# A change to a kernel

A Trainium2 kernel in raw Bass. Each change is traced through the code before it is run; then its result is given, and at the end why.

## The inputs

From the reference program:

~~~python
kernel_name = 'mk_decoder_postln_d1_seqx_r8_a974d6'
~~~

The reference program's inputs, by name, type and shape:

~~~text
x: float32 [4, 256, 256]
ctx_1024: float32 [4, 256, 128]
L0_attn_Wq: float32 [256, 256]
L0_attn_Wk: float32 [256, 256]
L0_attn_Wv: float32 [256, 256]
L0_attn_Wb: float32 [256, 16]
L0_attn_o_norm_weight: float32 [16]
L0_attn_Wo: float32 [256, 256]
L0_xattn_in_proj_w: float32 [256, 128]
L0_xattn_conv_w: float32 [256, 4]
L0_xattn_conv_b: float32 [256]
L0_xattn_x_proj_w: float32 [40, 256]
L0_xattn_dt_proj_w: float32 [256, 8]
L0_xattn_dt_proj_b: float32 [256]
L0_xattn_A_log: float32 [256, 16]
L0_xattn_D: float32 [256]
L0_ffn_shared_w1: float32 [2, 256, 176]
L0_ffn_shared_b1: float32 [2, 176]
L0_ffn_shared_w2: float32 [2, 176, 256]
L0_ffn_shared_b2: float32 [2, 256]
L0_ffn_routed_w1: float32 [16, 256, 176]
L0_ffn_routed_b1: float32 [16, 176]
L0_ffn_routed_w2: float32 [16, 176, 256]
L0_ffn_routed_b2: float32 [16, 256]
L0_ffn_centroids: float32 [16, 256]
L0_ffn_bias: float32 [16]
~~~

## The kernel

This version passes the check below. Parts that the changes do not touch are left out, as marked.

~~~python
from contextlib import ExitStack
import concourse.bass as bass
from concourse import mybir
F32 = mybir.dt.float32
BF16 = mybir.dt.bfloat16
F32R = mybir.dt.float32r
ALU = mybir.AluOpType
ACT = mybir.ActivationFunctionType
AX_X = mybir.AxisListType.X
P = 128
B, L, D = 4, 256, 256
T = B * L
KT = D // P
H, DH = 16, 16
HH = P // DH
C = 16
NC = L // C
W3 = 3 * C
CH = NC // 2
CLO = 2
BL = 2 * L
GB = 2
GT_ = GB * L
NG = B // GB
# ... lines 25 to 27 left out
NE, NSH, KR, DFF = 16, 2, 4, 176
NX = NE + NSH
FT = -(-NX * DFF // P)
FP = FT * P
EPS = 1e-5
# ... lines 33 to 50 stand in the diff
    return range((c - PU_FROM) * NC // steps, (c + 1 - PU_FROM) * NC // steps)
NITER = NG * DS
MID = 2
# ... lines 54 to 56 left out
NEEDS = {"gate": {("lnorm", 0), ("lnorm", 1), ("y_out", 0)}, "gates0": {("y_out", NG - 1)}}
# ... lines 58 to 61 left out
def order():
    chains = {x: [(n, b, pe, late) for b in range(x, B, 2) for n, pe, late in ATTENTION] for x in range(2)}
    chains[0] = chains[0][PRELUDE:]
    chains["ssm"] = [(n, 0, pe, late) for n, pe, late in SSM_START] + [s for i in range(NITER) for s in
                     [("pre", i, .5, 0), ("scan", i, .5, 0), ("add", i, 0, SSM_PERIOD)] + [("y_out", i // DS, 0, 4)] * (i % DS == DS - 1)]
    chains["mid"] = [(n, 0, pe, late) for n, pe, late in MIDDLE]
    ready = {0: 0, 1: SECOND, "ssm": 0, "mid": 0}
    done, steps, now = set(), [], 0
# ... lines 70 to 128 left out
    for n, _, _ in ATTENTION[:PRELUDE]:
# ... lines 130 to 149 left out
def decoder_layer(nc, x_tok_d, x_t_d, ctx_t_d, wqkvb_d, onorm_d, wo_d, inproj_d, convw_d, convb_d, xproj_d,
# ... lines 151 to 156 left out
    with ExitStack() as ctx:
        def sb(name, shape, dt=F32):
            return ctx.enter_context(nc.sbuf_tensor(name, shape, dt))
        def sem(name):
            return ctx.enter_context(nc.semaphore(name))
        def sems(name, n=2):
            return [sem(f"{name}{i}") for i in range(n)]
# ... lines 164 to 168 left out
        wo = sb("wo", [P, 2, D])
        onorm = sb("onorm", [P, 1])
        const = sb("const", [P, C_ALL])
# ... lines 172 to 180 left out
        qke = [sb(f"qke{x}", [P, 2, NC, W3]) for x in range(2)]
        vkp = [sb(f"vkp{x}", [P, 2, NC, W3]) for x in range(2)]
        beta_kc = [sb(f"beta_kc{x}", [P, BL]) for x in range(2)]
        at_g = [sb(f"at_g{x}", [P, BL]) for x in range(2)]
        tt_s = [sb(f"tt_s{x}", [P, BL]) for x in range(2)]
# ... lines 186 to 197 left out
        gsum = sb("gsum", [P, 4])
        g96 = sb("g96", [P, 4, 96])
        lmask = sb("lmask", [P, NE * NE])
# ... lines 201 to 207 stand in the diff
        du = sb_of_layer("du", [P, 2, T])
        delta = sb_of_layer("delta", [P, 2, T])
        u = sb_of_layer("u", [P, 2, T])
        wqkvb = sb_of_layer("wqkvb", [P, KT, 3 * D + H])
# ... lines 212 to 218 stand in the diff
        w2 = sb_of_layer("w2", [P, FT, D])
        b2 = sb_of_layer("b2", [NX, D])
        layer.close()
        spare = (half_blocks - FT * D - D) // D
        w1_lo = sb_of_layer("w1_lo", [P, KT, FP], F32R)
        sb_of_layer("pad_c0", [P, half_blocks - KT * FP])
        w2_lo = sb_of_layer("w2_lo", [P, FT, D], F32R)
        sb_of_layer("pad_c1", [P, half_blocks - FT * D - spare * D])
        w2_hi_a = sb_of_layer("w2_hi_a", [P, spare, D], F32R)
        w1_hi = sb_of_layer("w1_hi", [P, KT, FP], F32R)
        beside = (8 * GT_ + 6 * GT_ + 2 * GT_ - KT * FP) // D
        w2_hi_b = sb_of_layer("w2_hi_b", [P, beside, D], F32R)
        x_hl0 = sb_of_layer("x_hl0", [P, 2, KT, GT_], F32R)
        w2_hi_d = sb_of_layer("w2_hi_d", [P, 2 * T // D, D], F32R)
        x_hl1 = sb_of_layer("x_hl1", [P, 2, KT, GT_], F32R)
        left = FT - spare - beside - 2 * T // D
        w2_hi_c = sb_of_layer("w2_hi_c", [P, left, D], F32R)
        sb_of_layer("pad_c2", [P, KT * (3 * D + H) - left * D])
        hg_hi = [sb_of_layer(f"hg_hi{x}", [P, GT_], F32R) for x in range(2)]
        hg_lo = [sb_of_layer(f"hg_lo{x}", [P, GT_], F32R) for x in range(2)]
# ... lines 239 to 242 left out
        def w2_hi(ft):
            at, place = [r for r in w2_runs if r[0] <= ft][-1]
            return place[:, ft - at, :]
        ident = const[:, C_ID:C_ID + P]
        blk = const[:, C_BLK:C_BLK + P]
# ... lines 248 to 253 stand in the diff
        ctxT = arena_s[:, 2 * B * LP:2 * B * LP + T]
        dA = arena_s[:, 0:4 * GT_].rearrange("p (k n) -> p k n", k=2)
        dBu = arena_s[:, 4 * GT_:8 * GT_].rearrange("p (k n) -> p k n", k=2)
# ... lines 257 to 265 left out
        def hcn(t):
            return t.rearrange("p (h c n) -> p h c n", h=2, c=NC)
# ... lines 268 to 278 left out
        s_ld_w1 = sem("s_ld_w1")
        s_ld_w2 = sems("s_ld_w2_", len(w2_runs))
# ... lines 281 to 288 left out
        s_full = sems("s_full", 8)
        s_free = sems("s_free", 8)
# ... lines 291 to 306 left out
        s_bcopy = sem("s_bcopy")
        s_dbu = sem("s_dbu")
        s_cc = sem("s_cc")
# ... lines 310 to 316 stand in the diff
        s_bdram = sems("s_bdram")
        s_binst = sems("s_binst")
        s_v = sems("s_v")
        s_sq = sems("s_sq")
        s_clamp = sems("s_clamp")
# ... lines 322 to 328 stand in the diff
        s_kc = sems("s_kc")
        s_vc = sems("s_vc")
        s_tt = sems("s_tt")
# ... lines 332 to 338 stand in the diff
        s_ocopy = sems("s_ocopy")
        s_or = sems("s_or")
        s_on = sems("s_on")
        s_var = sems("s_var", 3)
        s_rstd = sems("s_rstd", 3)
        s_x2 = sems("s_x2_", B)
# ... lines 345 to 363 left out
        def _(sp):
            def load(dst, src, s):
                sp.dma_start(dst, src).then_inc(s, 16)
# ... lines 367 to 374 left out
            load(const[:, :], const_d, s_ld_c)
# ... lines 376 to 380 left out
            load(wo[:, :, :], wo_d.rearrange("(k p) n -> p k n", p=P), s_ld_att)
            def read(key):
                b_, n = turns[key]
                sp.wait_ge(s_full[b_], n + 1)
# ... lines 385 to 401 stand in the diff
                    sp.dma_start(binst[x][:, :], scr_b[b].rearrange("h (i e) -> (h i) e", i=16)).then_inc(s_binst[x], 16)
                if name == "move_a":
                    sp.wait_ge(s_at[x], 4 * (n + 1))
                    sp.dma_start(scr_a[b], at_g[x][:, :]).then_inc(s_adram[x], 16)
                    sp.wait_ge(s_adram[x], 16 * (n + 1))
# ... lines 407 to 414 stand in the diff
                    sp.wait_ge(s_tdram[x], 16 * (n + 1))
# ... lines 416 to 434 stand in the diff
                    load(sel[:, :], sel_d, s_ld_w1)
            for name, which in STEPS:
                step(name, which)
            read(("O", B - 1))
            for n, (at, place) in enumerate(w2_runs):
                tiles = slice(at, at + place.shape[1])
                load(w2[:, tiles, :], w2_d.rearrange("(f p) d -> p f d", p=P)[:, tiles, :], s_ld_w2[n])
            load(b2[:, :], b2_d, s_ld_b2)
            for n in range(8):
                sp.wait_ge(s_last, n + 1)
                sp.dma_start(out_d[P * n:P * (n + 1), :], xres[:, n, :]).then_inc(s_out, 16)
            sp.wait_ge(s_out, 16 * 8)
# ... lines 447 to 455 stand in the diff
            pool.dma_start(cent[:, :, :], cent_d.rearrange("(k p) e -> p k e", p=P)).then_inc(s_ld_small, 16)
            pool.dma_start(ebias[:, :], ebias_d.rearrange("(a e) -> a e", a=1).partition_broadcast(P)).then_inc(s_ld_small, 16)
            pool.wait_ge(s_du, 2)
            for i in range(NITER):
# ... lines 460 to 463 left out
                pool.tensor_tensor(dBu[:, i % 2, :].rearrange("p (e t) -> p e t", e=2), du[:, :, GT_ * th:GT_ * th + GT_],
                                   bsb[:, i % 2, :].unsqueeze(1).broadcast_to([P, 2, GT_]), ALU.mult).then_inc(s_dbu, 1)
            pool.wait_ge(s_yout, 2 * NG)
            pool.wait_ge(s_ld_w1, LD_W1)
            for kt in range(KT):
                pool.wait_ge(s_w1hi, kt + 1)
                pool.tensor_tensor(w1_lo[:, kt, :], w1[:, kt, :], w1_hi[:, kt, :], ALU.subtract).then_inc(s_w1lo, 1)
            def split_w2(runs):
                for n in runs:
                    at, place = w2_runs[n]
                    part = slice(at, at + place.shape[1])
                    pool.wait_ge(s_w2hi, n + 1)
                    pool.tensor_tensor(w2_lo[:, part, :], w2[:, part, :], place, ALU.subtract).then_inc(s_w2lo, 1)
            split_w2(W2_SPLITS[-1])
            for th in range(NG):
                for ft in range(FT):
                    i = FT * th + ft
                    pool.wait_ge(s_hghi, i + 1)
                    pool.tensor_tensor(hg_lo[i % 2][:, :], hrel[:, i % 2, :], hg_hi[i % 2][:, :], ALU.subtract).then_inc(s_hglo, 1)
# ... lines 483 to 485 left out
        def _(pe):
# ... lines 487 to 491 left out
            def filled(key, mm):
                mm.then_inc(s_full[turns[key][0]], 1)
# ... lines 494 to 500 left out
            def dt_rows():
                pe.wait_ge(s_u, 2)
                for th in range(NG):
                    k = ("xdbl", th)
                    o = fill(k)
                    for et in range(2):
                        mm = pe.matmul(o[0:104, :], xproj[:, et, :], u[:, et, GT_ * th:GT_ * th + GT_],
# ... lines 508 to 515 left out
            def broadcast_b(i):
# ... lines 517 to 519 left out
                pe.matmul(bank_b[:, :], eye3[:, n:n + 1].broadcast_to([96, P]), stk[:, GT_ * th:GT_ * th + GT_],
                          start=True, stop=True).then_inc(s_bb, 1)
            def broadcast_c(i):
                th, n = divmod(i, DS)
                if i:
# ... lines 525 to 532 stand in the diff
                if name in ("v", "b", "k", "q"):
                    if (name, b) == ("k", 0):
# ... lines 535 to 539 left out
                    for half in range(2):
                        to = o[:, :].rearrange("p (c w j) -> p w c j", c=NC, w=2)[:, half, :, :] if name == "v" \
                            else o[:, L * half:L * half + L]
                        for kt in range(KT):
                            if name == "b":
                                w = wb16[:, kt, P * half:P * half + P]
                            else:
                                at = {"q": 0, "k": D, "v": 2 * D}[name] + P * half
                                w = wqkvb[:, kt, at:at + P]
                            mm = pe.matmul(to, w, xT[:, kt, cols], start=(kt == 0), stop=(kt == KT - 1))
                    filled(k, mm)
# ... lines 551 to 553 left out
                    pe.wait_ge(s_sq[x], 2 * n + (name == "ssq") + 1)
                    filled(k, pe.matmul(o[:, :], blk, sq[x][:, :], start=True, stop=True))
# ... lines 556 to 628 stand in the diff
                    k = (name, b)
                    o = fill(k)
                    pe.wait_ge(s_osq[x], n + 1)
                    filled(k, pe.matmul(o[:, :], blk, sq[x][:, :], start=True, stop=True))
                if name == "wo":
# ... lines 634 to 638 left out
                    for tt in range(2):
                        for half in range(2):
                            at = L * half + P * tt
                            mm = pe.matmul(o[:, D * tt:D * tt + D], tmp_o[x][:, at:at + P], wo[:, half, :], start=(half == 0), stop=(half == 1))
                    filled(k, mm)
            def y_rows(th):
                for bb in range(GB):
# ... lines 646 to 648 left out
                    for lt in range(2):
                        for et in range(2):
                            at = GT_ * th + L * bb + P * lt
                            mm = pe.transpose(o[:, D * lt + P * et:D * lt + P * et + P], u[:, et, at:at + P], ident)
                    filled(k, mm)
            def x3_columns(th):
                for n in range(2):
# ... lines 656 to 658 left out
                    for kt in range(KT):
                        for lt in range(2):
                            at = L * kt + P * lt
                            mm = pe.transpose(o[:, at:at + P], xres[:, 4 * th + 2 * n + lt, P * kt:P * kt + P], ident)
                    filled(k, mm)
            def gates(th, part):
                if part == 0:
# ... lines 666 to 670 left out
                    for tt in range(4):
                        for kt in range(KT):
                            mm = pe.matmul(o[:, NE * tt:NE * tt + NE], xT[:, kt, GT_ * th + P * tt:GT_ * th + P * tt + P],
                                           cent[:, kt, :], start=(kt == 0), stop=(kt == KT - 1))
                    filled(k, mm)
                if part == GATE_PARTS - 2:
# ... lines 677 to 679 left out
                    for tt in range(4):
                        mm = pe.transpose(o[0:96, P * tt:P * tt + P], g96[:, tt, :], ident)
                    filled(k, mm)
            def experts(th):
                def hidden(ft):
# ... lines 685 to 690 left out
                    for kt in range(KT):
# ... lines 692 to 694 left out
                        mm = pe.matmul(o[:, :], w_lo, x_hl[th][:, 0, kt, :], start=False, stop=(kt == KT - 1))
# ... lines 696 to 701 left out
                def outputs(ft):
                    if th == 0:
                        pe.wait_ge(s_w2lo, sum(ft >= at for at, _ in w2_runs))
# ... lines 705 to 713 left out
                    for tt in range(4):
                        o = bank_y[tt // 2][:, D * (tt % 2):D * (tt % 2) + D]
                        mm = pe.matmul(o, hg_lo[i % 2][:, P * tt:P * tt + P], w_hi, start=False, stop=False, skip_group_check=True)
                    mm.then_inc(s_hguse, 1)
# ... lines 718 to 731 left out
                for tt in range(4):
                    o = bank_y[tt // 2][:, D * (tt % 2):D * (tt % 2) + D]
                    pe.matmul(o, gT[th][0:NX, P * tt:P * tt + P], b2[:, :], start=False, stop=True,
                              skip_group_check=True).then_inc(s_yacc, 1)
# ... lines 736 to 765 left out
        def _(act):
# ... lines 767 to 777 left out
            def signal(ins, s, count, key):
                ins.then_inc(s, 1)
                act.wait_ge(s, count)
                free(key)
            def prelude():
# ... lines 783 to 797 left out
                for th in range(NG):
                    o = take(("xdbl", th))
                    act.activation(dtlo[96:96 + DR, GT_ * th:GT_ * th + GT_], o[96:96 + DR, :], ACT.Copy).then_inc(s_dtlo, 1)
            def softplus(et):
# ... lines 802 to 810 left out
                link(act.activation(sp_z, sp_l, ACT.Exp, scale=-1.0))
                link(act.activation(sp_w, sp_z, ACT.Identity, bias=bias_col(BI_ONE)))
                act.activation(sp_l, sp_w, ACT.Ln).then_inc(s_sp, 1)
            def copy_b(i):
# ... lines 815 to 817 left out
                act.activation(bsb[:, i % 2, :], bank_b[:, :], ACT.Copy).then_inc(s_bcopy, 1)
            def decays(i):
                th, n = divmod(i, DS)
                if i >= 2:
                    act.wait_ge(s_scan, i - 1)
                for et in range(2):
# ... lines 824 to 829 stand in the diff
                if name == "v":
                    if n:
                        act.wait_ge(s_on[x], n)
                    signal(act.activation(v_w[x][:, :], take(k)[:, :], ACT.Silu),
                           s_v[x], n + 1, k)
                if name == "b":
                    signal(act.activation(beta_kc[x][:, :], take(k)[:, :], ACT.Sigmoid),
# ... lines 837 to 843 left out
                if name in ("ssk", "ssq"):
                    act.wait_ge(s_clamp[x], 2 * n + 1 + (name == "ssq"))
                    r = tmp_o[x][:, :]
# ... lines 847 to 872 stand in the diff
                    k = ("H", b)
                    act.wait_ge(s_rec[x], NREC * n + c)
                    o = hcn(bank[turns[k][0]][:, :])[:, :, c, :]
                    act.activation(hcn(tt_s[x][:, :])[:, :, c + 1, :], o, ACT.Copy).then_inc(s_s[x], 1)
# ... lines 877 to 882 stand in the diff
                    act.activation(sq[x][:, :], o[:, :], ACT.Square).then_inc(s_osq[x], 1)
                    link(act.activation(tmp_o[x][:, :], o[:, :], ACT.Copy))
                    act.nop().then_inc(s_ocopy[x], 1)
                    free(k)
                if name == "ms":
                    r = v_w[x][:, :]
                    link(act.activation(r, take(k)[:, :], ACT.Ln, scale=1.0 / DH, bias=bias_col(BI_EPS)))
                    free(k)
# ... lines 891 to 897 stand in the diff
                        act.activation(w1_hi[:, kt, :], w1[:, kt, :], ACT.Copy).then_inc(s_w1hi, 1)
            norms = [0] * 3
            def rstd(g):
# ... lines 901 to 903 left out
                act.activation(ln_r[g][:, :], ln_r[g][:, :], ACT.Exp, scale=-0.5).then_inc(s_rstd[g], 1)
# ... lines 905 to 911 left out
            def x3_columns(th):
                for n in range(2):
                    k = ("x3T", th, n)
                    o = take(k)[:, :].rearrange("p (k t) -> p k t", k=KT)
                    at = GT_ * th + L * n
                    signal(act.activation(xT[:, :, at:at + L], o, ACT.Copy),
                           s_x3T, 2 * th + n + 1, k)
            def split_x3(th):
                if th == 0:
                    act.wait_ge(s_gstk, 1)
                act.activation(x_hl[th][:, 0, :, :], xT[:, :, GT_ * th:GT_ * th + GT_], ACT.Copy).then_inc(s_xhi, 1)
            def gates(th, part):
# ... lines 924 to 931 left out
                if part == GATE_PARTS - 2:
                    act.activation(gT[th], take(("gT", th))[0:32, :], ACT.Copy).then_inc(s_gT, 1)
            def split_w2(runs):
                for n in runs:
                    at, place = w2_runs[n]
                    act.wait_ge(s_ld_w2[n], 16)
                    act.activation(place, w2[:, at:at + place.shape[1], :], ACT.Copy).then_inc(s_w2hi, 1)
# ... lines 939 to 988 left out
        def _(dve):
# ... lines 990 to 1000 left out
            def signal(ins, s, count, key):
                ins.then_inc(s, 1)
                dve.wait_ge(s, count)
                free(key)
# ... lines 1005 to 1019 left out
            def norm_apply(g, first, tiles, done):
                dve.wait_ge(s_rstd[g], norms[g])
                for tt in range(tiles):
                    dve.tensor_scalar(xres[:, first + tt, :], xres[:, first + tt, :], ln_mv[g][:, tt, 0:1],
                                      ln_r[g][:, tt:tt + 1], ALU.subtract, ALU.mult).then_inc(done, 1)
            def prelude():
                dve.wait_ge(s_ld_ssm, LD_SSM)
                dve.wait_ge(s_pad, 1)
                for et in range(2):
# ... lines 1029 to 1031 left out
                    for k in range(1, DC):
                        ins = dve.scalar_tensor_tensor(out=v, in0=xpad[:, et, :, k:k + L], scalar=convw[:, et, k:k + 1],
# ... lines 1034 to 1046 left out
                for x in range(2):
                    dve.tensor_copy(qke[x][:, :, :, 2 * C:W3].rearrange("p h c n -> p (h c) n"),
                                    eye16.unsqueeze(1).broadcast_to([P, 2 * NC, C])).then_inc(s_eye, 1)
# ... lines 1050 to 1068 left out
            def softplus(et):
# ... lines 1070 to 1076 left out
                dve.tensor_tensor(du[:, et, :], delta[:, et, :], u[:, et, :], ALU.mult).then_inc(s_du, 1)
# ... lines 1078 to 1087 left out
            def add_states(i):
# ... lines 1089 to 1096 left out
                else:
                    link(dve.tensor_tensor(ysum, ysum, hC, ALU.add))
            def y_out(th):
                if th == 0:
                    dve.wait_ge(s_ld_small, 80)
                c_ = slice(GT_ * th, GT_ * th + GT_)
                for et in range(2):
                    dve.scalar_tensor_tensor(out=u[:, et, c_], in0=u[:, et, c_], scalar=dskip[:, et:et + 1],
                                             in1=ysum[:, GT_ * et:GT_ * et + GT_], op0=ALU.mult, op1=ALU.add).then_inc(s_yout, 1)
            def solve(b, rows):
                x, n = b % 2, b // 2
                a_t = at_g[x][:, :].rearrange("p (s c t) -> p s c t", s=C, c=CLO)
                t_t = tt_s[x][:, :].rearrange("p (j c t) -> p j c t", j=C, c=CLO)
# ... lines 1110 to 1116 stand in the diff
                            if c < CLO - 1:
                                link(ins)
                        link(ins)
# ... lines 1120 to 1122 left out
                    a = a_t[:, 0:t, :, t].rearrange("p s c -> p c s").unsqueeze(2).broadcast_to([P, CLO, t, t])
                    link(dve.tensor_tensor(prod, a, t_t[:, 0:t, :, 0:t].rearrange("p j c s -> p c j s"), ALU.mult))
                    link(dve.tensor_reduce(t_t[:, 0:t, :, t].rearrange("p j c -> p c j"), prod, AX_X, ALU.add, negate=True))
                    if t == C - 1:
                        dve.wait_ge(s_binst[x], 16 * (n + 1))
                        bt = binst[x][:, :].rearrange("p (c j) -> p j c", c=CLO).unsqueeze(3).broadcast_to([P, C, CLO, C])
                        link(dve.tensor_tensor(t_t, t_t, bt, ALU.mult))
                        dve.nop().then_inc(s_tt[x], 1)
            def step(name, b):
                x, n = b % 2, b // 2
                k = (name, b)
                if name == "v":
                    dve.wait_ge(s_v[x], n + 1)
                    dve.transpose(vkp[x][:, :, :, 0:C].rearrange("p h c n -> p c h n"),
                                  v_w[x][:, :].rearrange("p (c h n) -> p c h n", c=NC, h=2)).then_inc(s_vc[x], 1)
                if name in ("ssk", "ssq"):
# ... lines 1139 to 1141 left out
                    signal(dve.tensor_scalar(r, o[:, :], 1e-24, None, ALU.max),
                           s_clamp[x], w + 1, k)
                    dve.wait_ge(s_rs[x], w + 1)
                    k = (name[2], b)
                    o = take(k)
                    if name == "ssq":
# ... lines 1148 to 1154 stand in the diff
                        link(dve.tensor_tensor(qke[x][:, :, :, C:2 * C], hcn(k_uv[x][:, :]), hcn(beta_kc[x][:, :]), ALU.mult))
                if name[0] == "P":
                    half, ch = divmod(int(name[1]), 2)
                    o = take(k)[:, 0:CH * W3].rearrange("p (c n) -> p c n", c=CH)
                    cs = slice(CH * ch, CH * ch + CH)
                    dve.tensor_tensor(vkp[x][:, half, cs, 2 * C:W3], o[:, :, 0:C],
                                      mask_p.unsqueeze(1).broadcast_to([P, CH, C]), ALU.mult).then_inc(s_dve, 1)
                    chain[0] += 1
                    dve.tensor_tensor(hcn(at_g[x][:, :])[:, half, cs, :], o[:, :, C:2 * C],
                                      mask_a.unsqueeze(1).broadcast_to([P, CH, C]), ALU.mult).then_inc(s_at[x], 1)
                if name[:5] == "solve":
                    solve(b, [range(0, 8), range(8, 12), range(12, 16)][int(name[5])])
# ... lines 1167 to 1180 stand in the diff
                    if b == 0:
                        dve.wait_ge(s_ld_small, 80)
                        dve.wait_ge(s_ld_att, LD_ATT)
                    v = tmp_o[x][:, :]
                    dve.scalar_tensor_tensor(out=v, in0=v, scalar=onorm[:, 0:1], in1=v_w[x][:, :],
                                             op0=ALU.mult, op1=ALU.mult).then_inc(s_on[x], 1)
                if name == "ln":
                    k = ("wo", b)
                    xr = xres[:, 2 * b:2 * b + 2, :]
                    link(dve.tensor_tensor(xr, xr, take(k)[:, :].rearrange("p (t d) -> p t d", t=2), ALU.add))
                    free(k)
                    norm_stats(x, 2 * b, 2)
                if name == "lnorm":
                    norm_apply(x, 2 * b, 2, s_x2[b])
            def gate(th):
                dve.wait_ge(s_yout, 2 * (th + 1))
                for bb in range(GB):
# ... lines 1198 to 1201 left out
                    dve.tensor_tensor(yv, yv, delta[:, :, L * b:L * b + L], ALU.mult).then_inc(s_ys, 1)
# ... lines 1203 to 1209 left out
            def split_x3(th):
                dve.wait_ge(s_xhi, th + 1)
                dve.tensor_tensor(x_hl[th][:, 1, :, :], xT[:, :, GT_ * th:GT_ * th + GT_], x_hl[th][:, 0, :, :],
                                  ALU.subtract).then_inc(s_xlo, 1)
# ... lines 1214 to 1321 left out
def kernel(**inputs):
# ... lines 1323 to 1333 left out
        return np.concatenate([shared, routed], axis=0)
    wv = v["L0_attn_Wv"].reshape(D, 2, HH // 2, 2, DH).transpose(0, 3, 2, 1, 4).reshape(D, D)
    w1 = np.zeros((D, FP), np.float32)
    w1[:, :NX * DFF] = side_by_side(v["L0_ffn_shared_w1"], v["L0_ffn_routed_w1"]).transpose(1, 0, 2).reshape(D, NX * DFF)
    b1 = np.zeros((FP,), np.float32)
    b1[:NX * DFF] = side_by_side(v["L0_ffn_shared_b1"], v["L0_ffn_routed_b1"]).reshape(-1)
    w2 = np.zeros((FP, D), np.float32)
    w2[:NX * DFF] = side_by_side(v["L0_ffn_shared_w2"], v["L0_ffn_routed_w2"]).reshape(NX * DFF, D)
    b2 = side_by_side(v["L0_ffn_shared_b2"], v["L0_ffn_routed_b2"])
    const = np.zeros((P, C_ALL), np.float32)
    row, col = np.arange(P)[:, None], np.arange(P)[None, :]
    c16 = np.arange(C)[None, :]
    const[:, C_ID:C_ID + P] = row == col
    const[:, C_BLK:C_BLK + P] = row // DH == col // DH
    const[:, C_E:C_E + C] = row % C == c16
    const[:, C_MA:C_MA + C] = c16 > row % C
    const[:, C_MP:C_MP + C] = c16 >= row % C
    const[:, C_BIAS + BI_ONE] = 1.0
# ... lines 1352 to 1357 stand in the diff
    arrays = {
        "x_tok": v["x"].reshape(T, D),
        "x_t": v["x"].reshape(T, D).T,
        "ctx_t": v["ctx_1024"].reshape(T, DM).T,
        "wqkvb": np.concatenate([v["L0_attn_Wq"], v["L0_attn_Wk"], wv, v["L0_attn_Wb"]], axis=1),
        "onorm": np.tile(v["L0_attn_o_norm_weight"], HH).reshape(P, 1),
        "wo": v["L0_attn_Wo"],
# ... lines 1365 to 1390 left out
~~~

## The check

Each version is built for the chip and then run in the instruction-level simulator with its race detector on. The run must end, and the outputs must be finite and agree with the reference within bounds. A version can fail by a data race, a semaphore race, a deadlock, NaN or inf, wrong values, a read of memory that it has not written, or a refusal by the build. The simulator fills memory that was never written with NaN and refuses most reads of bytes that still belong to an earlier tile.

## Change 1, to the kernel above

~~~diff
--- before.py
+++ after.py
@@ -33,18 +33,26 @@
 LN2 = 0.6931471805599453
 SCALE_LOG2 = 20
 LN_EXP = "natural_log_exp_and_others"
+HT = 2
+TP = HT * DH
+NT = P // TP
 C_ID, C_BLK, C_E, C_MA, C_MP, C_BIAS = 0, 128, 256, 272, 288, 304
+C_HM = C_BIAS + 4
+C_HN = C_HM + HT
+C_HE = C_HN + HT
 BI_ONE, BI_EPS, BI_K, BI_Q = range(4)
-C_ALL = C_BIAS + 4
+C_ALL = C_HE + HT * C
+TILE_K, TILE_KT, TILE_T, TILE_W = range(4)
+TILE_U, TILE_S, TILE_G = TILE_K, TILE_KT, TILE_T
 NREC = NC - 2
 ATTENTION = [("k", 2.7, 0), ("v", 1.2, 1.5), ("b", 1.7, 0.5), ("ssk", 0.9, 0), ("q", 1.7, 1), ("ssq", 0.4, 2),
-             ("move_k", 0, 4),
+             ("tile_k", 0, 2.5), ("move_b", 0, 0),
              ("P0", 1.7, 0), ("P1", 1.7, 0), ("P2", 1.7, 1), ("P3", 1.7, 3), ("move_a", 0, 4),
-             ("solve0", 0, 4), ("solve1", 0, 1), ("solve2", 0, 4), ("move_t", 0, 8), ("expand_t", 0, 6),
-             ("UW0", 3.4, 4), ("UW1", 3.4, 1), ("expand_w", 0, 0.5), ("H", 8.8, 4.5),
-             ("GQ0", 3.4, 1), ("GQ1", 2.9, 2), ("expand_gu", 1.5, 7)]
+             ("solve0", 0, 4), ("solve1", 0, 1), ("solve2", 0, 4), ("move_t", 0, 8), ("tile_t", 0, 2.5),
+             ("UW0", 3.4, 1), ("UW1", 3.4, 2), ("H", 8.8, 1),
+             ("GQ0", 3.4, 1), ("GQ1", 2.9, 2), ("tile_u", 0, 1)]
 ATTENTION += [(f"S{c}", 1, 1) for c in range(1, NREC + 1)]
-ATTENTION += [("expand_s", 0, 12.5), ("O0", 3.4, 0), ("O1", 3.4, 0.5), ("ms", 0.9, 3.5), ("wo", 1.7, 0), ("ln", 0, 3), ("lnorm", 0, 1)]
+ATTENTION += [("tile_s", 0, 2.5), ("O0", 3.4, 0), ("O1", 3.4, 0.5), ("ms", 0.9, 3.5), ("wo", 1.7, 0), ("ln", 0, 3), ("lnorm", 0, 1)]
 PU_FROM = 4
 def pu_chunks(c):
     steps = NREC + 1 - PU_FROM
@@ -201,7 +209,12 @@
         layer = ctx.enter_context(ExitStack())
         def sb_of_layer(name, shape, dt=F32):
             return layer.enter_context(nc.sbuf_tensor(name, shape, dt))
-        bd_all = sb_of_layer("bd_all", [P, 2, 2, 2 * NC, P])
+        half_blocks = 2 * P * 2 * NC
+        tiles = []
+        for x in range(2):
+            tiles.append([sb_of_layer(f"tiles{x}_{k}", [P, 2, NC, HT, DH]) for k in range(4)])
+            if 4 * 2 * NC * TP < half_blocks:
+                sb_of_layer(f"pad_a{x}", [P, half_blocks - 4 * 2 * NC * TP])
         arena_s = sb_of_layer("arena_s", [P, 8 * GT_])
         arena_h = sb_of_layer("arena_h", [P, 6 * GT_])
         bsb = sb_of_layer("bsb", [P, 2, GT_])
@@ -212,7 +225,6 @@
         k_uv = [sb_of_layer(f"k_uv{x}", [P, BL]) for x in range(2)]
         v_w = [sb_of_layer(f"v_w{x}", [P, BL]) for x in range(2)]
         layer.close()
-        half_blocks = 2 * P * 2 * NC
         w1 = sb_of_layer("w1", [P, KT, FP])
         sel = sb_of_layer("sel", [96, FP], BF16)
         sb_of_layer("pad_b0", [P, half_blocks - KT * FP - FP // 2])
@@ -248,6 +260,9 @@
         eye16 = const[:, C_E:C_E + C]
         mask_a = const[:, C_MA:C_MA + C]
         mask_p = const[:, C_MP:C_MP + C]
+        head_mask = const[:, C_HM:C_HM + HT]
+        head_minus = const[:, C_HN:C_HN + HT]
+        head_eye = const[:, C_HE:C_HE + HT * C].rearrange("p (g n) -> p g n", g=HT)
         def bias_col(i):
             return const[:, C_BIAS + i:C_BIAS + i + 1]
         xpad = arena_s[:, 0:2 * B * LP].rearrange("p (e b l) -> p e b l", e=2, b=B)
@@ -310,7 +325,6 @@
         s_hc = sem("s_hc")
         s_yout = sem("s_yout")
         s_rec = sems("s_rec")
-        s_zero = sem("s_zero")
         s_wb = sem("s_wb")
         s_eye = sem("s_eye")
         s_beta = sems("s_beta")
@@ -322,7 +336,11 @@
         s_rs = sems("s_rs")
         s_k = sems("s_k")
         s_qk = sems("s_qk")
-        s_exp = [sems(f"s_exp{x}_") for x in range(2)]
+        s_tile_k = sems("s_tile_k")
+        s_tile_t = sems("s_tile_t")
+        s_tile_w = sems("s_tile_w")
+        s_tile_u = sems("s_tile_u")
+        s_tile_s = sems("s_tile_s")
         s_at = sems("s_at")
         s_adram = sems("s_adram")
         s_ain = sems("s_ain")
@@ -332,7 +350,6 @@
         s_tdram = sems("s_tdram")
         s_tcp = sems("s_tcp")
         s_uv = sems("s_uv")
-        s_w = sems("s_w")
         s_gq = sems("s_gq")
         s_s = sems("s_s")
         s_osq = sems("s_osq")
@@ -385,17 +402,9 @@
             def heads():
                 for h in range(HH):
                     yield h, slice(DH * h, DH * h + DH)
-            def expand(x, k, src):
-                for h, r in heads():
-                    sp.dma_start(bd_all[r, x, k, :, r], src[r, :].rearrange("p (b n) -> p b n", n=C)).then_inc(s_exp[x][k], 16)
             def step(name, b):
                 x, n = b % 2, b // 2
-                if name == "move_k":
-                    sp.wait_ge(s_zero, 2 * x + 2)
-                    sp.wait_ge(s_k[x], n + 1)
-                    if n:
-                        read(("O", b - 2))
-                    expand(x, 1, k_uv[x])
+                if name == "move_b":
                     sp.wait_ge(s_beta[x], n + 1)
                     sp.dma_start(scr_b[b], beta_kc[x][0:P:DH, :]).then_inc(s_bdram[x], 16)
                     sp.wait_ge(s_bdram[x], 16 * (n + 1))
@@ -407,8 +416,6 @@
                     for h, r in heads():
                         sp.dma_start(at_g[x][r, :].rearrange("i (t e) -> i t e", t=C),
                                      scr_a[b, r, :].rearrange("t (i e) -> i t e", i=16)).then_inc(s_ain[x], 16)
-                    sp.wait_ge(s_kc[x], 4 * (n + 1))
-                    expand(x, 0, beta_kc[x])
                 if name == "move_t":
                     sp.wait_ge(s_tt[x], n + 1)
                     sp.dma_start(scr_t[b], tt_s[x][:, :]).then_inc(s_tdram[x], 16)
@@ -416,19 +423,6 @@
                     for h, r in heads():
                         sp.dma_start(at_g[x][r, :].rearrange("p (i e) -> p i e", i=16),
                                      scr_t[b, r, :].rearrange("i (j e) -> j i e", j=C)).then_inc(s_tcp[x], 16)
-                if name == "expand_t":
-                    sp.wait_ge(s_tcp[x], 128 * (n + 1))
-                    expand(x, 1, at_g[x])
-                if name == "expand_w":
-                    sp.wait_ge(s_w[x], 2 * (n + 1))
-                    expand(x, 1, v_w[x])
-                if name == "expand_gu":
-                    sp.wait_ge(s_gq[x], 4 * (n + 1))
-                    expand(x, 0, at_g[x])
-                    expand(x, 1, k_uv[x])
-                if name == "expand_s":
-                    sp.wait_ge(s_s[x], (NC - 1) * (n + 1))
-                    expand(x, 0, tt_s[x])
                 if (name, b) == ("ln", B - 2):
                     read(("O", B - 2))
                     load(w1[:, :, :], w1_d.rearrange("(k p) f -> p k f", p=P), s_ld_w1)
@@ -447,9 +441,6 @@
         @block.gpsimd
         def _(pool):
             pool.memset(xpad[:, :, :, 0:DC - 1], 0.0).then_inc(s_pad, 1)
-            for x in range(2):
-                for k in range(2):
-                    pool.memset(bd_all[:, x, k, :, :], 0.0).then_inc(s_zero, 1)
             pool.dma_start(dskip[:, :], dskip_d).then_inc(s_ld_small, 16)
             pool.dma_start(onorm[:, :], onorm_d).then_inc(s_ld_small, 16)
             pool.dma_start(b1[:, :], b1_d).then_inc(s_ld_small, 16)
@@ -525,8 +516,12 @@
                     pe.wait_ge(s_hc, i)
                 pe.matmul(bank_c[:, :], eye3[:, DS + n:DS + n + 1].broadcast_to([96, P]), stk[:, GT_ * th:GT_ * th + GT_],
                           start=True, stop=True).then_inc(s_cc, 1)
-            def blocks(x, k, half, c):
-                return bd_all[:, x, k, NC * half + c, :]
+            def products(o, at, x, k, half, c, moving, start, stop):
+                for t in range(NT):
+                    r = slice(TP * t, TP * t + TP)
+                    mm = pe.matmul(o[r, at], tiles[x][k][r, half, c, :, :].rearrange("p g n -> p (g n)"), moving[r],
+                                   start=start, stop=stop, skip_group_check=True)
+                return mm
             def step(name, b):
                 x, n = b % 2, b // 2
                 cols = slice(L * b, L * b + L)
@@ -556,73 +551,70 @@
                 if name[0] == "P":
                     half, ch = divmod(int(name[1]), 2)
                     if name == "P0":
-                        pe.wait_ge(s_exp[x][1], 128 * (4 * n + 1))
+                        pe.wait_ge(s_tile_k[x], HT * (n + 1))
                         pe.wait_ge(s_qk[x], n + 1)
                     k = (name, b)
                     o = fill(k)
                     for j in range(CH):
                         c = CH * ch + j
-                        mm = pe.matmul(o[:, W3 * j:W3 * j + W3], blocks(x, 1, half, c), qke[x][:, half, c, :], start=True, stop=True)
+                        mm = products(o, slice(W3 * j, W3 * j + W3), x, TILE_K, half, c, qke[x][:, half, c, :], True, True)
                     filled(k, mm)
                 if name[:2] == "UW":
-                    pe.wait_ge(s_exp[x][1], 128 * (4 * n + 2))
+                    pe.wait_ge(s_tile_t[x], HT * (n + 1))
                     pe.wait_ge(s_kc[x], 4 * (n + 1))
                     pe.wait_ge(s_vc[x], n + 1)
                     half = int(name[2])
                     k = (name, b)
                     o = fill(k)
                     for c in range(NC):
-                        mm = pe.matmul(o[:, 2 * C * c:2 * C * c + 2 * C], blocks(x, 1, half, c), vkp[x][:, half, c, 0:2 * C], start=True, stop=True)
+                        mm = products(o, slice(2 * C * c, 2 * C * c + 2 * C), x, TILE_T, half, c, vkp[x][:, half, c, 0:2 * C], True, True)
                     filled(k, mm)
                 if name == "H":
-                    pe.wait_ge(s_exp[x][0], 128 * (3 * n + 1))
                     pe.wait_ge(s_uv[x], 2 * (n + 1))
                     k = (name, b)
                     o = fill(k)
                     for half in range(2):
                         for c in range(NC):
                             at = L * half + C * c
-                            mm = pe.matmul(o[:, at:at + C], blocks(x, 0, half, c), hcn(k_uv[x][:, :])[:, half, c, :],
-                                           start=(half == 0 and c == 0), stop=False, skip_group_check=True)
+                            mm = products(o, slice(at, at + C), x, TILE_KT, half, c, hcn(k_uv[x][:, :])[:, half, c, :],
+                                          half == 0 and c == 0, False)
                     filled(k, mm)
                 if name[:2] == "GQ":
-                    pe.wait_ge(s_exp[x][1], 128 * (4 * n + 3))
                     half = int(name[2])
+                    pe.wait_ge(s_tile_w[x], 2 * n + half + 1)
                     k = (name, b)
                     o = fill(k)
                     for c in range(NC):
-                        mm = pe.matmul(o[:, 2 * C * c:2 * C * c + 2 * C], blocks(x, 1, half, c), vkp[x][:, half, c, C:W3], start=True, stop=True)
+                        mm = products(o, slice(2 * C * c, 2 * C * c + 2 * C), x, TILE_W, half, c, vkp[x][:, half, c, C:W3], True, True)
                     filled(k, mm)
                 if name[0] == "S":
                     c = int(name[1:])
                     if c == 1:
-                        pe.wait_ge(s_exp[x][0], 128 * (3 * n + 2))
+                        pe.wait_ge(s_gq[x], 2 * (HT + 1) * (n + 1))
                     o = bank[turns[("H", b)][0]]
                     pe.wait_ge(s_s[x], (NC - 1) * n + c)
                     for half in range(2):
                         at = L * half + C * c
-                        mm = pe.matmul(o[:, at:at + C], blocks(x, 0, half, c), hcn(tt_s[x][:, :])[:, half, c, :],
-                                       start=False, stop=True, skip_group_check=True)
+                        mm = products(o, slice(at, at + C), x, TILE_G, half, c, hcn(tt_s[x][:, :])[:, half, c, :], False, True)
                     mm.then_inc(s_rec[x], 1)
                     if c >= PU_FROM:
                         if c == PU_FROM:
-                            pe.wait_ge(s_exp[x][1], 128 * (4 * n + 4))
+                            pe.wait_ge(s_tile_u[x], HT * (n + 1))
                             fill(("O", b))
                         o = bank[turns[("O", b)][0]]
                         for own in pu_chunks(c):
                             for half in range(2):
                                 at = L * half + C * own
-                                pe.matmul(o[:, at:at + C], blocks(x, 1, half, own), vkp[x][:, half, own, 2 * C:W3],
-                                          start=(own == 0 and half == 0), stop=False, skip_group_check=True)
+                                products(o, slice(at, at + C), x, TILE_U, half, own, vkp[x][:, half, own, 2 * C:W3],
+                                         own == 0 and half == 0, False)
                 if name[0] == "O":
                     half = int(name[1])
                     if half == 0:
-                        pe.wait_ge(s_exp[x][0], 128 * (3 * n + 3))
+                        pe.wait_ge(s_tile_s[x], HT * (n + 1))
                     o = bank[turns[("O", b)][0]]
                     for c in range(1, NC):
                         at = L * half + C * c
-                        mm = pe.matmul(o[:, at:at + C], blocks(x, 0, half, c), qke[x][:, half, c, 0:C],
-                                       start=False, stop=True, skip_group_check=True)
+                        mm = products(o, slice(at, at + C), x, TILE_S, half, c, qke[x][:, half, c, 0:C], False, True)
                     if half == 1:
                         filled(("O", b), mm)
                 if name == "ms":
@@ -824,6 +816,10 @@
                     o = dA[:, i % 2, GT_ * et:GT_ * et + GT_].rearrange("p (b l) -> p b l", b=GB)[:, :, 1:L]
                     src = delta[:, et, GT_ * th:GT_ * th + GT_].rearrange("p (b l) -> p b l", b=GB)[:, :, 1:L]
                     act.activation(o, src, ACT.Exp, scale=negA[:, et, n:n + 1]).then_inc(s_dA, 1)
+            def spread(x, kind, src, done):
+                for g in range(HT):
+                    act.activation(tiles[x][kind][:, :, :, g, :], hcn(src[:, :]), ACT.Copy,
+                                   scale=head_mask[:, g:g + 1]).then_inc(done[x], 1)
             def step(name, b):
                 x, n = b % 2, b // 2
                 k = (name, b)
@@ -847,26 +843,32 @@
                     link(act.activation(r, r, ACT.Ln, scale=float(2 ** SCALE_LOG2)))
                     act.activation(r, r, ACT.Exp, scale=-0.5,
                                    bias=bias_col(BI_Q if name == "ssq" else BI_K)).then_inc(s_rs[x], 1)
+                if name == "tile_k":
+                    act.wait_ge(s_k[x], n + 1)
+                    spread(x, TILE_K, k_uv[x], s_tile_k)
                 if name[0] == "P":
                     w = int(name[1])
                     half, ch = divmod(w, 2)
                     o = take(k)[:, 0:CH * W3].rearrange("p (c n) -> p c n", c=CH)[:, :, 2 * C:W3]
                     act.wait_ge(s_at[x], 4 * n + w + 1)
-                    if w == 0:
-                        act.wait_ge(s_bdram[x], 16 * (n + 1))
                     cs = slice(CH * ch, CH * ch + CH)
-                    act.activation(vkp[x][:, half, cs, C:2 * C], o, ACT.Copy)
-                    signal(act.activation(hcn(beta_kc[x][:, :])[:, half, cs, :], o, ACT.Copy),
+                    for g in range(HT):
+                        act.activation(tiles[x][TILE_KT][:, half, cs, g, :], o, ACT.Copy, scale=head_mask[:, g:g + 1])
+                    signal(act.activation(vkp[x][:, half, cs, C:2 * C], o, ACT.Copy),
                            s_kc[x], 4 * n + w + 1, k)
+                if name == "tile_t":
+                    act.wait_ge(s_tcp[x], 128 * (n + 1))
+                    spread(x, TILE_T, at_g[x], s_tile_t)
                 if name[:2] == "UW":
                     half = int(name[2])
                     o = take(k)[:, :].rearrange("p (c n) -> p c n", c=NC)[:, :, 0:C]
-                    act.wait_ge(s_w[x], 2 * n + half + 1)
+                    act.wait_ge(s_tile_w[x], 2 * n + half + 1)
                     signal(act.activation(hcn(k_uv[x][:, :])[:, half, :, :], o, ACT.Copy),
                            s_uv[x], 2 * n + half + 1, k)
+                if name == "tile_u":
+                    spread(x, TILE_U, k_uv[x], s_tile_u)
                 if name == "H":
                     o = take(k)
-                    act.wait_ge(s_exp[x][1], 128 * (4 * n + 2))
                     act.activation(hcn(tt_s[x][:, :])[:, :, 1, :], hcn(o[:, :])[:, :, 0, :], ACT.Copy).then_inc(s_s[x], 1)
                 if name[0] == "S":
                     c = int(name[1:])
@@ -877,6 +879,8 @@
                     if c == NREC:
                         act.wait_ge(s_s[x], (NC - 1) * (n + 1))
                         free(k)
+                if name == "tile_s":
+                    spread(x, TILE_S, tt_s[x], s_tile_s)
                 if name == "O1":
                     k = ("O", b)
                     o = take(k)
@@ -891,7 +895,7 @@
                     act.activation(r, r, ACT.Exp, scale=-0.5).then_inc(s_or[x], 1)
                 if name == "ln":
                     rstd(x)
-                if (name, b) == ("expand_s", B - 1):
+                if (name, b) == ("tile_s", B - 1):
                     act.wait_ge(s_yout, 2 * NG)
                     act.wait_ge(s_ld_w1, LD_W1)
                     for kt in range(KT):
@@ -1110,7 +1114,7 @@
                 for t in rows:
                     if t == 0:
                         if n:
-                            dve.wait_ge(s_exp[x][0], 128 * 3 * n)
+                            dve.wait_ge(s_tile_s[x], HT * n)
                         link(dve.memset(tt_s[x][:, :], 0.0))
                         for c in range(CLO):
                             ins = dve.memset(tt_s[x][:, C * c:C * c + (CLO * C + 1) * (C - 1) + 1:CLO * C + 1], 1.0)
@@ -1148,7 +1152,7 @@
                         signal(dve.tensor_tensor(qke[x][:, :, :, 0:C], hcn(o[:, :]), hcn(r), ALU.mult),
                                s_qk[x], n + 1, k)
                     else:
-                        signal(dve.tensor_tensor(hcn(k_uv[x][:, :]), hcn(o[:, :]), hcn(r), ALU.mult),
+                        signal(dve.tensor_tensor(k_uv[x][:, :], o[:, :], r, ALU.mult),
                                s_k[x], n + 1, k)
                         dve.wait_ge(s_beta[x], n + 1)
                         dve.wait_ge(s_eye, 2)
@@ -1167,14 +1171,17 @@
                 if name[:2] == "UW":
                     half = int(name[2])
                     o = take(k)[:, :].rearrange("p (c n) -> p c n", c=NC)[:, :, C:2 * C]
-                    dve.tensor_copy(hcn(v_w[x][:, :])[:, half, :, :], o).then_inc(s_w[x], 1)
+                    dve.tensor_tensor(tiles[x][TILE_W][:, half, :, :, :], o.unsqueeze(2).broadcast_to([P, NC, HT, C]),
+                                      head_mask.unsqueeze(1).unsqueeze(3).broadcast_to([P, NC, HT, C]), ALU.mult).then_inc(s_tile_w[x], 1)
                 if name[:2] == "GQ":
                     half = int(name[2])
                     o = take(k)[:, :].rearrange("p (c n) -> p c n", c=NC)
-                    dve.tensor_tensor(hcn(at_g[x][:, :])[:, half, :, :], eye16.unsqueeze(1).broadcast_to([P, NC, C]),
-                                      o[:, :, 0:C], ALU.subtract).then_inc(s_gq[x], 1)
+                    for g in range(HT):
+                        dve.scalar_tensor_tensor(out=tiles[x][TILE_G][:, half, :, g, :], in0=o[:, :, 0:C], scalar=head_minus[:, g:g + 1],
+                                                 in1=head_eye[:, g:g + 1, :].broadcast_to([P, NC, C]),
+                                                 op0=ALU.mult, op1=ALU.add).then_inc(s_gq[x], 1)
                     signal(dve.tensor_tensor(qke[x][:, half, :, 0:C], qke[x][:, half, :, 0:C], o[:, :, C:2 * C], ALU.subtract),
-                           s_gq[x], 2 * (2 * n + half + 1), k)
+                           s_gq[x], (HT + 1) * (2 * n + half + 1), k)
                 if name == "ms":
                     dve.wait_ge(s_or[x], n + 1)
                     dve.wait_ge(s_ocopy[x], n + 1)
@@ -1352,6 +1359,11 @@
     const[:, C_BIAS + BI_EPS] = EPS
     const[:, C_BIAS + BI_K] = 0.5 * SCALE_LOG2 * LN2
     const[:, C_BIAS + BI_Q] = 0.5 * SCALE_LOG2 * LN2 - 2 * LN2
+    for g in range(HT):
+        own = (row[:, 0] // DH % HT == g).astype(np.float32)
+        const[:, C_HM + g] = own
+        const[:, C_HN + g] = -own
+        const[:, C_HE + C * g:C_HE + C * g + C] = own[:, None] * (row % C == c16)
     lmask = np.tile((np.arange(NE)[None, :] < np.arange(NE)[:, None]).reshape(1, -1), (P, 1)).astype(np.float32)
     eye3 = (np.arange(96)[:, None] % 32 == np.arange(2 * DS)[None, :]).astype(ml_dtypes.bfloat16)
     sel = (np.arange(96)[:, None] % 32 == np.arange(FP)[None, :] // DFF).astype(ml_dtypes.bfloat16)
~~~

### Trace

1. Hunks in order.
 - Constants: HT=2, TP=32, NT=4; C_HM=308, C_HN=310, C_HE=312, C_ALL=344. Slot indices K=0, KT=1, T=2, W=3, with U, S, G sharing 0, 1, 2. Step names change.
 - Layer: bd_all becomes four tiles per x plus a pad; half_blocks moves up; three const views are added.
 - Semaphores: s_zero, s_exp and s_w go; s_tile_k/t/w/u/s come.
 - SP: move_k becomes move_b, and all expand steps go. Pool: the zero memsets go.
 - PE: `blocks` becomes `products`, four 32x32 matmuls.
 - ACT: `spread`, tile_k/t/u/s, and KT written in P. DVE: W and G written straight into tiles, a flat k_uv product, and the tt_s wait.
 - Host: the mask columns.

2. Layout. A tile is 2*16*2*16 = 1024 floats; four make 4096, and the pad is 8192-4096 = 4096. Each x therefore holds 8192 floats, as half of bd_all did (2*32*128), and arena_s keeps its offset. FP=3200, so w1 takes 6400 floats and sel 1600, which sit in the x=0 half; w2 and b2 (6400+256) sit in the x=1 half. Is w1 loaded over live tiles0? SP first runs `read(("O", B - 2))`, which is batch 2, the last of x=0. Every write to tiles0 precedes that fill, because PE waits on each tile semaphore. w2 follows `read(("O", B - 1))` likewise. const grows by 144 bytes; the total cannot be formed from the printed lines.

3. Algebra. `spread` writes tile[row,g,n] = src[row,n]*own_g(row), with own_g = (row//16 % 2 == g). For rows 32t..32t+31 the stationary operand has columns g*16+n, so output partition 32t+16g+n receives only head 2t+g. That is the old block diagonal. G is -own*o + own*eye, which is (eye-o) masked. W is o*own. The zeros come from finite values times 0; chunk 0 of tt_s, which tile_s also copies, still holds solve data, so it is written and finite.

4. PE legality. Operands start at partitions 0, 32, 64, 96, and the output starts at the same ones. The Trainium skill's TensorE page allows these four positions and takes row tile from the operand start and column tile from the output start. Could the four row tiles collide in one bank? The PSUM page warns about different row tiles sharing a bank, and the collision it measured is in one bank and quadrant. Here row tile t writes only quadrant t, always, so two row tiles never meet in a quadrant. Its guard by bank and quadrant is met.

5. Accumulation bits. H passes start for half 0, c 0, for t=0..3: each clears its own quadrant's bits before that quadrant's other columns are written. At c=4, `pu_chunks(4)` is range(0,1), with 11 steps; own=0, half=0 gives start once per quadrant, then all others add or overwrite. P, UW and GQ use start on every product with disjoint columns and no addition, so cleared bits do no harm. Only the t=3 matmul increments; matmuls complete in program order by the TensorE page, so the one increment covers all four.

6. TILE_K, n=0: DVE signals s_k=1, ACT waits for 1 and raises s_tile_k to 2, PE P0 waits HT*1=2. n=1: 4 against 4. The slot's rewrite as U: ACT has taken P0..P3, so PE has finished reading K. U reads k_uv, written by ACT itself in UW; `signal` waits s_uv to 2(n+1) first. PE waits s_tile_u 2(n+1) at c=4. For b=2, ACT tile_k follows its own take of O for b=0, which ends the U reads.

7. KT and S. P runs two masked copies, then vkp with s_kc. Only the third increments; ACT is strict FIFO, and PE waits s_kc 4(n+1) before UW, hence before H. Four P steps cover two halves by two chunk groups of 8. S overwrites KT after ACT took H. Are tt_s values complete? s_s gains 1+14=15 per batch, and the S14 step waits (NC-1)(n+1)=15, then 30. PE O0 waits s_tile_s 2, then 4. Batch 2's KT writes come after ACT took O of batch 0.

8. T and G. tile_t waits s_tcp 128(n+1), eight DMAs of 16; UW waits s_tile_t 2(n+1). G is written by DVE after take(GQ0), filled after UW1 on the in-order PE, so T is no longer read. s_gq: three increments per half, waits at 3, 6, then 9, 12; PE S1 waits 6(n+1). Consistent. The next tile_t on ACT follows its s_rec waits, past all G reads.

9. W. DVE raises s_tile_w once per half; GQ waits 2n+half+1. ACT waits the same value before reading that PSUM bank in UW, so the two engines do not read it together. Rewriting W for b=2 follows DVE's own GQ takes of b=0. The multiply has [P,16,2,16] on all operands with three free dims, one PSUM input and one SBUF input, both starting at partition 0.

10. Removed waits, one by one.
 - ACT P0's s_bdram guarded beta_kc, which P no longer writes. The next writer is Sigmoid for b+2. SP waits s_bdram before the binst DMA; DVE waits s_binst at t=15, then s_tt, then s_tcp, which ACT waits in tile_t. Ordered.
 - ACT H's s_exp wait guarded tt_s against the move_t DMA: SP waits s_tdram before the s_tcp DMAs, and ACT's tile_t wait comes before H.
 - SP's read of O before move_k: binst reuse is behind SP's own s_tt wait of b-2 in move_t.
 - DVE memset of tt_s: s_tile_s >= 2n covers the copies; the S matmuls reading tt_s ended before ACT's last s_rec wait.

11. k_uv and v_w. DVE rewriting k_uv for b=2 comes after its ms wait on s_or, which follows O, which follows s_tile_u, so both the U spread and the H moving reads are done. ACT's UW write follows its P takes, after PE waited s_tile_k. v_w is now read before ms only by the transpose, with s_vc awaited by PE in UW.

12. Other operands. head_mask slices are [P,1] scales; a per-partition scale pointer is legal on ACTIVATE, and Copy is in every table set. const is already used by ACT through bias_col in ssk and by DVE through eye16 and masks, before the new columns are. The schedule helpers (lines 54 to 56, 58 to 61, 70 to 128 and 130 to 149) are left out. New names starting with "tile" or "move" match no one-letter prefix test. No wait points at a later step: tile_u needs only UW, and S4 comes after it.

13. Weighing. No fault follows from the printed lines. The riskiest new access is four row tiles writing one bank back to back, closed by `o[r, at]` sharing `r` with the operands, so each keeps its own quadrant; next is beta_kc reuse, closed by tile_t's s_tcp wait. The forecast is a pass, with residual doubt about the SBUF total and the builder's handling of small tiles.

Verdict before the run: it passes the check (chance of passing: 87 in 100).

### Result

The version passed the check. It also gave the right result on a Trainium2 chip.

## Why change 1 passed

A near version failed with a data race:

~~~text
RaceCondition: Single-core race (core 0)
WRITE(tiles1_2) without proper synchronization with prior op WRITE(w1) that updates s_ld_w1 to 16, but this WRITE only waited on s_ld_w1 >= 0. The prior op is SDMA packets on HWDGE queue of SP (qSPDynamicHW) engines 0,1,2,3,4,5,6,7,8,9,10,11,12,13,14,15 (#95 on engine 0).
Prior Instruction I-172 :  SP DMACopy wait:S[s_full5]>=13 out=[dt.float32@w1_set:[[6400, 128], [3200, 2], [1, 3200]]] in=[dt.float32@in_w1_set:[[3200, 128], [409600, 2], [1, 3200]]] queue=qSPDynamicHW mode=Copy oob_is_err=True cce_op=AluOpType.bypass single_packet=False ant_dge_precooked=True  update:S[s_ld_w1]+=16
[cut]
~~~

From that version to this one:

~~~diff
--- before.py
+++ after.py
@@ -210,6 +210,10 @@
         def sb_of_layer(name, shape, dt=F32):
             return layer.enter_context(nc.sbuf_tensor(name, shape, dt))
-        tiles = [[sb_of_layer(f"tiles{x}_{k}", [P, 2, NC, HT, DH]) for k in range(4)] for x in range(2)]
-        sb_of_layer("pad_a0", [P, 4 * P * 2 * NC - 8 * 2 * NC * TP]) if 8 * 2 * NC * TP < 4 * P * 2 * NC else None
+        half_blocks = 2 * P * 2 * NC
+        tiles = []
+        for x in range(2):
+            tiles.append([sb_of_layer(f"tiles{x}_{k}", [P, 2, NC, HT, DH]) for k in range(4)])
+            if 4 * 2 * NC * TP < half_blocks:
+                sb_of_layer(f"pad_a{x}", [P, half_blocks - 4 * 2 * NC * TP])
         arena_s = sb_of_layer("arena_s", [P, 8 * GT_])
         arena_h = sb_of_layer("arena_h", [P, 6 * GT_])
@@ -222,5 +226,4 @@
         v_w = [sb_of_layer(f"v_w{x}", [P, BL]) for x in range(2)]
         layer.close()
-        half_blocks = 2 * P * 2 * NC
         w1 = sb_of_layer("w1", [P, KT, FP])
         sel = sb_of_layer("sel", [96, FP], BF16)
~~~

The easiest place to break was memory reuse after `layer.close()`: `w1` and `sel` take the same bytes as the tiles, and SP loads them after only `read(("O", B - 2))`. That closes batch 2 (x=0), while batch 3 (x=1) may still be writing and reading `tiles1`.

Each x has four tiles of 2*16*2*16 = 1024 floats, 4096 in all. In the near version both sets lay back to back, so `tiles1_2` sat at 6144 to 7167. `w1` has 2*3200 = 6400 floats and covers 0 to 6399, so the two share 6144 to 6399. The message names exactly this pair: a `tiles1_2` write that waited only on `s_ld_w1 >= 0`, against SP's I-172 load of `w1`. By the same sums, `tiles1_0` and `tiles1_1` lay under `w1` too.

Here `sb_of_layer(f"pad_a{x}", ...)` adds 8192-4096 = 4096 floats after each set, so `tiles1` starts at 8192. `w1` plus `sel` (6400+1600) ends at 8000. `w2`, which starts at 8192, loads only after `read(("O", B - 1))`.

The deciding rule comes from the code and the message: where bytes are shared by two names and one use is a write, the uses must be ordered, here by a wait, and the load's wait covers x=0 only. The near version on a chip: not run.

The trace in hindsight. The forecast was right. Step 2 decided it: it placed `w1` and `sel` in the x=0 half and `w2` in the x=1 half and matched each load to its read of O, which is the boundary the near version broke. Step 13 nevertheless ranked the row tiles as riskiest and did not name this placement. The pass settles the open doubts on the SBUF total and on the builder taking 32-row products; the chip's right result also supports step 4, where each row tile keeps its own quadrant. Step 12 noted that the schedule helpers are left out, so the order of steps was partly unseen.

To carry over. When a buffer that shares bytes with later-loaded weights shrinks or is split, recompute each half's offset and check that every load lands only on the half whose last use its wait covers.
